# A change to a kernel

A Trainium2 kernel in raw Bass. Each change is traced through the code before it is run; then its result is given, and at the end why.

## The inputs

The reference program's inputs, by name, type and shape:

~~~text
x: float32 [32, 112, 512]
ctx_2048: float32 [32, 375, 512]
mask_BxS2_bf1: bool [32, 375]
L0_xattn_Wq: float32 [512, 512]
L0_xattn_Wk: float32 [512, 512]
L0_xattn_Wv: float32 [512, 512]
L0_xattn_Wo: float32 [512, 512]
L0_xattn_ln_gamma: float32 [512]
L0_xattn_ln_beta: float32 [512]
L0_xattn_gate: float32 [1]
~~~

## The kernel

This version passes the check below. Parts that the changes do not touch are left out, as marked.

~~~python
from contextlib import ExitStack
import concourse.bass as bass
from concourse import mybir
F32 = mybir.dt.float32
F32R = mybir.dt.float32r
U8 = mybir.dt.uint8
ALU = mybir.AluOpType
ACT = mybir.ActivationFunctionType
AX = mybir.AxisListType
B, T, S, D = 32, 112, 375, 512
HEADS, HD = 16, 32
KT = D // 128
HC = 128 // HD
ST, SP_ = 3, 125
SE = S + 1
GB = 4
GROUPS = B // GB
GN = GB * T
SLOTS = B * KT
TILES = B * T // 128
RING = 256
PAIRS = SLOTS // 2
HT = HC * T
BLK = HT // 32
NB = 6
VB = 3
XB = 4
QB = 3
SCALE = float(HD) ** -0.5
EPS = 1e-5
LOWEST = -3e38
WARM_UP = 9
PASSES = ((0, 0), (0, 1), (1, 0))
def xattn(nc, xT, x, ctx, ctxT, mask, wqT, wkT, wvT, woT, gamma, beta, gate, out, row_max):
    es = ExitStack()
    with es:
        def sb(name, shape, dt=F32):
            return es.enter_context(nc.sbuf_tensor(name, shape, dt))
        def sem(name):
            return es.enter_context(nc.semaphore(name))
        w_kvo = [sb(f"w_{w}", [128, 2, KT, D], F32R) for w in "kvo"]
        wk, wv, wo = w_kvo
        WN = KT * D
        QN = KT * T
        STAGED = 2 * GB * QN
        shared_q = sb("shared_q", [128, STAGED + QB * QN + 4 * WN])
# ... lines 47 to 53 left out
        q_kept = nc.dram_tensor("q_kept", (GROUPS, 128, GB * QN), F32, kind="Internal").ap()
        XR = 4 * KT * GN + 9 * 128
        shared_r = sb("shared_r", [128, XR], F32R)
        behind_r = nc.sbuf_base
        def cut_r(at, *shape):
            n = 1
            for k in shape:
                n *= k
            names = "abcd"[:len(shape)]
            ap = shared_r[:, at:at + n].rearrange(
                f"p ({' '.join(names)}) -> p {' '.join(names)}", **dict(zip(names, shape)))
            return at + n, ap
        at, xr = cut_r(0, 2, 2, KT, GN)
        at, cT = cut_r(0, 2, 2, KT, SE)
        at, oT = cut_r(at, 2, KT, RING)
# ... lines 69 to 75 left out
        place, at = {}, 0
# ... lines 77 to 82 left out
        XRAW = 2 * WN
        def cut_f(name):
            return shared_f[:, place[name]:place[name] + sizes[name]]
        xraw = shared_f[:, XRAW:XRAW + 2 * KT * GN].rearrange("p (g c n) -> p g c n", g=2, c=KT)
        MASK = XRAW + 2 * KT * GN
# ... lines 88 to 90 left out
        pv = cut_f("pv")
# ... lines 92 to 123 left out
        part_kept = nc.dram_tensor("part_kept", (32, HC, HT // 8), F32, kind="Internal").ap()
        share_kept = nc.dram_tensor("share_kept", (64, 32), F32, kind="Internal").ap()
        psum_all = es.enter_context(nc.psum_tensor("banks", [128, 8, 512], F32))
        bank = [psum_all[:, i, :] for i in range(8)]
        KB, VO = 6, 7
        SUMMED = B - 3
# ... lines 130 to 178 left out
        rstd_done = sem("rstd_done")
# ... lines 180 to 183 left out
        k_done = sem("k_done")
        v_mm = sem("v_mm")
        v_done = sem("v_done")
        s_mm = sem("s_mm")
        s_row = sem("s_row")
        s_out = sem("s_out")
# ... lines 190 to 195 left out
        exp_done = sem("exp_done")
        sum_half = sem("sum_half")
        sum_done = sem("sum_done")
        pv_mm = sem("pv_mm")
        pv_out = sem("pv_out")
        dsum_done = sem("dsum_done")
        rden_done = sem("rden_done")
        rspread_done = sem("rspread_done")
        o_norm = sem("o_norm")
        part_done = sem("part_done")
# ... lines 206 to 212 left out
        o_hi = sem("o_hi")
        o_done = sem("o_done")
        y_mm = sem("y_mm")
        xb_done = sem("xb_done")
# ... lines 217 to 227 left out
        wT = {"k": wkT, "v": wvT, "o": woT}
        def need(engine, s, value):
            if value > 0:
                engine.wait_ge(s, value)
        def q_bank(g, m):
            return bank[KT + (m + 2) % KT] if g else bank[m]
        def score_place(n, j):
            r = 3 * (n % 2) + j
            if r < 2:
                return (0, 1, 2, 3), (r, r, r, r)
            if r < 4:
                return (0, 1, 4, 5), (r, r, r - 2, r - 2)
            return (2, 3, 4, 5), (r - 2, r - 2, r - 2, r - 2)
        def score_view(n, j):
            banks, places = score_place(n, j)
            at = [512 * b + T * q for b, q in zip(banks, places)]
            whole = psum_all[0:SP_, 0, 0:T]
            return bass.AP(tensor=whole.tensor, offset=at[0],
                           ap=[whole.ap[0], [at[2] - at[0], 2], [512, 2], [1, T]])
        def whole(b):
            return 0 <= b < B - 1
        def pair(m):
            return 0 <= m < PAIRS
        def last_half(i):
            return pv[:, (B - 1) % 2 * HT + 2 * T * i:(B - 1) % 2 * HT + 2 * T * (i + 1)]
        def last_pair(i):
            return last_half(i).rearrange("p (c t) -> p c t", c=2)
        def pair_of(a, i):
            at = (B - 1) * T % RING
            return oT[:, a, 2 * i:2 * i + 2, at:at + T]
        x_rows = x.rearrange("b t d -> (b t) d")
        out_rows = out.rearrange("b t d -> (b t) d")
        def tile_of(b):
            return b - 1 - b // 8 if 0 <= b < B and b % 8 else None
        def tiles(b):
            return b - b // 8 if b > 0 else 0
        def pieces(b):
            at = b * T % RING
            n = min(T, RING - at)
            return [(0, at, n)] + ([(n, 0, T - n)] if n < T else [])
        def sums_of(b):
            return pv[:, b % 2 * HT:b % 2 * HT + HT].rearrange("p (c t) -> p c t", c=KT)
        def load_ctx(queue, m):
            need(queue, c_done, m - 2 * KT + 1)
            queue.dma_start(cn[:, m % (2 * KT), :], ctxT_v[m // KT, :, m % KT, :]) \
                .then_inc(ld_ctx[m % (2 * KT)], 16)
        def load_rows(queue, c):
            need(queue, stats_done, c)
            for part in (slice(0, 120), slice(120, SP_)):
                queue.dma_start(rows[part, :, :], rows_v[c, part, :, :]).then_inc(ld_rows, 16)
        @block.sync
        def _(sync):
            def load_xT(n):
                g = n % 2
                sync.dma_start(xraw[:, g, :, :], xT_v[:, :, n * GN:n * GN + GN]) \
                    .then_inc(ld_xT[g], 16)
            def load_w(w, dst):
                sync.dma_start(dst, wT[w].rearrange("(c p) n -> p c n", p=128)).then_inc(ld_w[w], 16)
            def load_x(t):
                need(sync, stored[t % XB], t // XB * 16)
                sync.dma_start(xy[:, t % XB, :], x_rows[128 * t:128 * t + 128, :]) \
                    .then_inc(ld_x[t % XB], 16)
            def store(t):
                sync.wait_ge(y_done, t + 1)
                sync.dma_start(out_rows[128 * t:128 * t + 128, :], xy[:, t % XB, :]) \
                    .then_inc(stored[t % XB], 16)
            def keep_q(n):
                sync.wait_ge(q_out, n * KT + KT)
                sync.dma_start(q_kept[n, :, :], staged[:, n % 2, :, :, :]
                               .rearrange("p b c t -> p (b c t)")).then_inc(kept[n % 2], 16)
            def load_q(c):
                if c < GB:
                    sync.wait_ge(kept[0], 16)
                if c >= QB:
                    sync.wait_ge(s_mm, 2 * (c - QB) + 2)
                sync.dma_start(qT[:, c % QB, :, :].rearrange("p c t -> p (c t)"),
                               q_kept[c // GB, :, c % GB * QN:c % GB * QN + QN]) \
                    .then_inc(ld_q[c % QB], 16)
# ... lines 306 to 343 left out
            def store_maxima(p):
                q = p % 2
                if p > 1:
                    sync.wait_ge(ld_max[q], p // 2 * 16)
                sync.wait_ge(quad_max, p + 1)
                sync.dma_start(bass.AP(
                    tensor=row_max.tensor, offset=q * 32 * HC * ST * BLK,
                    ap=[[ST * BLK, HC], [HC * ST * BLK, 32], [1, ST * BLK]]), rmax[:, q, :]) \
                    .then_inc(max_stored[q], 16)
            def load_maxima(p):
                q = p % 2
                sync.wait_ge(max_stored[q], p // 2 * 16 + 16)
                if p > 1:
                    sync.wait_ge(top_done, p - 1)
                sync.dma_start(x4[q][:, :], bass.AP(
                    tensor=row_max.tensor, offset=q * 32 * HC * ST * BLK,
                    ap=[[0, HC], [HC * ST * BLK, 32], [1, HC * ST * BLK]])).then_inc(ld_max[q], 16)
            def store_parts(b):
                need(sync, ld_parts, 16 * b)
                sync.wait_ge(part_done, b * KT + KT)
                sync.dma_start(bass.AP(tensor=part_kept.tensor, offset=0,
                                       ap=[[HT // 8, HC], [HC * HT // 8, 32], [1, HT // 8]]),
                               parts[:, :]).then_inc(parts_stored, 16)
            def load_parts(b):
                sync.wait_ge(parts_stored, 16 * b + 16)
                need(sync, whole_done, b)
                sync.dma_start(part4[:, :], part_kept.rearrange("a q k -> a (q k)")) \
                    .then_inc(ld_parts, 16)
            def store_shares(b):
                need(sync, ld_shares, 64 * b)
                sync.wait_ge(share_done, b + 1)
                sync.dma_start(share_kept.rearrange("(i r) a -> r i a", i=2),
                               share_rows[:, :].rearrange("r (i a) -> r i a", i=2)) \
                    .then_inc(shares_stored, 16)
            def load_shares(b):
                sync.wait_ge(shares_stored, 16 * b + 16)
                need(sync, o_norm, b)
                for h in range(HC):
                    sync.dma_start(rshare[HD * h:HD * h + HD, :].rearrange("p (u t) -> p u t", u=KT),
                                   bass.AP(tensor=share_kept.tensor, offset=T * h,
                                           ap=[[0, HD], [HT, KT], [1, T]])) \
                        .then_inc(ld_shares, 16)
            def summed(b):
                return 0 <= b < SUMMED
            for m in range(PAIRS):
                c, odd = divmod(m, 2)
                if summed(c - 2):
                    if odd:
                        store_shares(c - 2)
                    else:
                        store_parts(c - 2)
                store_maxima(2 * m)
# ... lines 396 to 398 left out
                if summed(c - 2):
                    if odd:
                        load_shares(c - 2)
                    else:
                        load_parts(c - 2)
                for n in (2 * m + 8, 2 * m + 9):
                    if n < SLOTS:
                        load_ctx(sync, n)
                if odd and c + 3 < B:
                    load_rows(sync, c + 3)
                if not odd:
                    if tile_of(c - 4) is not None:
                        store(tile_of(c - 4))
                    if QB <= c + 2 < B:
                        load_q(c + 2)
                if odd and tile_of(c) is not None and tile_of(c) >= XB:
                    load_x(tile_of(c))
            for t in range(tiles(B - 5), TILES):
# ... lines 417 to 420 left out
        def _(pool):
# ... lines 422 to 429 left out
            def mask_bias():
                pool.wait_ge(mask_out, 1)
                pool.tensor_scalar(maskT[0:SP_, :, :], maskT[0:SP_, :, :], -1.0, 3e38,
                                   ALU.add, ALU.mult).then_inc(mask_step, 1)
                pool.wait_ge(mask_step, 1)
                pool.tensor_scalar(maskT[0:SP_, :, :], maskT[0:SP_, :, :], 3e38, None, ALU.mult) \
                    .then_inc(mask_step, 1)
                pool.wait_ge(mask_step, 2)
            STEPS = 5
            steps = [0]
            def then(ins):
                ins.then_inc(ln_step, 1)
                steps[0] = steps[0] + 1
                pool.wait_ge(ln_step, steps[0])
            def row_statistics(c):
                P = SP_
# ... lines 446 to 452 left out
                if c > 1:
                    pool.wait_ge(s_out, (c - 1) * KT * ST)
                    pool.wait_ge(v_done, (c - 1) * ST)
                pool.tensor_tensor(rstd[:P, c % 2, :], tmp[:P, :], rs0[:P, :], ALU.mult) \
                    .then_inc(rstd_done, 1)
            def products(dst, raw, factor, s_step, s_ready):
                for k in range(KT):
                    to = dst if k == 0 else part
                    if k > 1:
                        pool.wait_ge(s_step, 2 * k - 1)
                    pool.tensor_scalar(to[:, :], raw[:, k, :], factor[:, k:k + 1], None, ALU.mult) \
                        .then_inc(s_step, 1)
                    if k > 0:
                        pool.wait_ge(s_step, 2 * k)
                        pool.tensor_tensor(dst[:, :], dst[:, :], part[:, :], ALU.add) \
                            .then_inc(s_step if k < KT - 1 else s_ready, 1)
            def context_lo(m):
                p, k = m // KT % 2, m % KT
                pool.wait_ge(c_hi, m + 1 - KT)
                pool.tensor_tensor(cT[:, p, 1, k, 0:S], cn[:, m % (2 * KT), :],
                                   cT[:, p, 0, k, 0:S].bitcast(F32), ALU.subtract) \
                    .then_inc(c_done, 1)
            def add_bias(t):
                pool.wait_ge(ld_x[t % XB], (t // XB + 1) * 16)
                pool.tensor_tensor(xy[:, t % XB, :], xy[:, t % XB, :], gbo[:, :], ALU.add) \
                    .then_inc(xb_done, 1)
            def result(t):
                pool.wait_ge(xb_done, t + 1)
                pool.wait_ge(y_out, t + 1)
                pool.tensor_tensor(xy[:, t % XB, :], xy[:, t % XB, :], gated[:, :], ALU.add) \
                    .then_inc(y_done, 1)
            def normalised(b):
                o = pv[:, b % 2 * HT:b % 2 * HT + HT]
                if b < SUMMED:
                    pool.wait_ge(ld_shares, 64 * b + 64)
                    pool.wait_ge(pv_out, b * KT + KT)
                    pool.tensor_tensor(o, o, rshare[:, :], ALU.mult).then_inc(o_norm, 1)
                else:
                    pool.wait_ge(rspread_done, b - SUMMED + 1)
                    pool.tensor_tensor(o, o, rspread[:, :], ALU.mult).then_inc(o_norm, 1)
            def low_half(b):
                pool.wait_ge(o_hi, b + 1)
                for t, at, n in pieces(b):
                    last = pool.tensor_tensor(oT[:, 1, :, at:at + n], sums_of(b)[:, :, t:t + n],
                                              oT[:, 0, :, at:at + n].bitcast(F32), ALU.subtract)
                last.then_inc(o_done, 1)
            def sum_chunks(p):
                q, h = p % NB, p % 2
                pool.wait_ge(exp_done, p * ST + 2)
                if p - 2 < SUMMED * KT:
                    need(pool, part_done, p - 1)
                else:
                    pool.wait_ge(pv_mm, p - 1)
                pool.tensor_tensor(psum[0:SP_, h, :], prob[0:SP_, q, 0, :], prob[0:SP_, q, 1, :],
                                   ALU.add).then_inc(sum_half, 1)
                pool.wait_ge(sum_half, p + 1)
                pool.wait_ge(exp_done, p * ST + 3)
                pool.tensor_tensor(psum[0:SP_, h, :], psum[0:SP_, h, :], prob[0:SP_, q, 2, :],
                                   ALU.add).then_inc(sum_done, 1)
            def slot_pair(m):
                c, odd = divmod(m, 2)
                if m == 0:
                    mask_bias()
                if pair(m - 2):
                    sum_chunks(2 * m - 4)
                    sum_chunks(2 * m - 3)
                if not odd and m >= 0:
                    if c > 2:
                        normalised(c - 3)
# ... lines 522 to 524 left out
                    if m == PAIRS - 2:
                        normalised(B - 3)
                    if c + 1 < B and c > 0:
                        row_statistics(c + 1)
                if odd and tile_of(c - 3) is not None:
                    result(tile_of(c - 3))
                if m == PAIRS - 2:
# ... lines 532 to 551 left out
            for w in "kvo":
                pool.wait_ge(w_done[w], KT)
            for q in range(NB):
                pool.memset(prob[96:128, q, :, :], LOWEST).then_inc(low_done, 1)
            pool.wait_ge(q_out, GROUPS * KT)
            for q in range(2):
                pool.memset(psum[96:128, q, :], 0.0).then_inc(low_done, 1)
            pool.wait_ge(low_done, NB + 2)
            pool.wait_ge(c_done, KT)
            for m in range(-1, PAIRS):
# ... lines 562 to 573 left out
        def _(act):
            def load_x0(k):
                act.dma_start(xraw[:, 0, k, :], xT_v[:, k, 0:GN]).then_inc(ld_x0[k], 16)
            load_x0(0)
            act.wait_ge(ident_step, 2)
            act.activation(tmp[:, :], half[:, :], ACT.Copy)
            for k in range(1, KT):
                load_x0(k)
            for k in range(KT):
                act.wait_ge(ld_wq[k], 16)
                act.activation(wq[:, 0, k, :], raw_q[:, k, :], ACT.Copy).then_inc(wq_hi, 1)
            act.wait_ge(ld_const, 48)
            act.activation(gat[:, :], gat[:, :], ACT.Tanh).then_inc(gate_done, 1)
            def q_group(n):
                if n > 1:
                    act.wait_ge(kept[n % 2], n // 2 * 16)
                for m in range(KT):
                    act.wait_ge(q_mm, n * KT + m + 1)
                    act.activation(staged[:, n % 2, :, m, :], q_bank(n % 2, m)[:, 0:GN]
                                   .rearrange("p (b t) -> p b t", t=T), ACT.Copy).then_inc(q_out, 1)
            def context_hi(m):
                c, k = divmod(m, KT)
                act.wait_ge(ld_ctx[m % (2 * KT)], (m // (2 * KT) + 1) * 16)
                if k == 0 and c > 1:
                    act.wait_ge(k_mm, (c - 1) * KT)
                    act.wait_ge(v_mm, (c - 1) * ST)
                act.activation(cT[:, c % 2, 0, k, 0:S], cn[:, m % (2 * KT), :], ACT.Copy) \
                    .then_inc(c_hi, 1)
            def weight_hi(w, raw, dst):
                for k in range(KT):
                    if w == "o":
                        act.wait_ge(ld_w[w], 16)
                    else:
                        act.wait_ge(centred[w], k + 1)
                    act.activation(dst[:, 0, k, :], raw[:, k, :], ACT.Copy).then_inc(w_hi[w], 1)
            q_group(0)
            q_group(1)
            weight_hi("o", raw_o, wo)
            weight_hi("k", raw_k, wk)
            q_group(2)
            weight_hi("v", raw_v, wv)
            q_group(3)
            act.wait_ge(bv_mm, 1)
            act.activation(bv[:, :], bv_bank, ACT.Copy, scale=float(D)).then_inc(bv_out, 1)
            q_group(4)
            q_group(5)
            act.wait_ge(bo_mm, 1)
            act.activation(gbo[:, :], bo_bank, ACT.Copy, scale=gat[:, 0:1]) \
                .then_inc(bo_out, 1)
            q_group(6)
            q_group(7)
            def scores_out(n):
                c, u = divmod(n, KT)
                act.wait_ge(s_mm, n // 2 + 1)
                if u == 0:
                    act.wait_ge(rstd_done, c + 1)
                if n == 0:
                    act.wait_ge(mask_step, 2)
                if n < NB:
                    act.wait_ge(low_done, n + 1)
                for j in range(ST):
                    act.activation(prob[0:SP_, n % NB, j, :]
                                   .rearrange("p (a h t) -> p a h t", a=2, h=2),
                                   score_view(n, j), ACT.Identity,
                                   bias=maskT[0:SP_, j, c:c + 1],
                                   scale=rstd[0:SP_, c % 2, j:j + 1]).then_inc(s_out, 1)
            def exponential(n):
                for j in range(ST):
                    act.wait_ge(sub_done, n * ST + j + 1)
                    act.activation(prob[0:SP_, n % NB, j, :], prob[0:SP_, n % NB, j, :],
                                   ACT.Exp, scale=SCALE).then_inc(exp_done, 1)
            def k_out(n):
                act.wait_ge(k_mm, n + 1)
                act.activation(kT[:, n % 2, :], bank[KB][:, 0:SE], ACT.Copy).then_inc(k_done, 1)
            def v_out(c, j, b=VO):
                act.wait_ge(v_mm, c * ST + j + 1)
                if j == 0:
                    act.wait_ge(rstd_done, c + 1)
                act.activation(v_sb[0:SP_, c % VB, j, :], bank[b][0:SP_, :], ACT.Copy,
                               scale=rstd[0:SP_, c % 2, j:j + 1]).then_inc(v_done, 1)
            def high_half(b):
                act.wait_ge(o_norm, b + 1)
                need(act, y_mm, (b * T - RING + T - 1) // 128 + 1)
                for t, at, n in pieces(b):
                    last = act.activation(oT[:, 0, :, at:at + n], sums_of(b)[:, :, t:t + n], ACT.Copy)
                last.then_inc(o_hi, 1)
            def gated_out(t, at=VO):
                act.wait_ge(y_mm, t + 1)
                need(act, y_done, t)
                act.activation(gated[:, :], bank[at], ACT.Copy, scale=gat[:, 0:1]) \
                    .then_inc(y_out, 1)
            def last_high(i):
                act.wait_ge(last_norm, i + 1)
                act.activation(pair_of(0, i), last_pair(i), ACT.Copy).then_inc(last_hi, 1)
            def weighted_out(p, b=KB):
                act.wait_ge(pv_mm, p + 2)
                if p == (B - 2) * KT:
                    act.wait_ge(dsum_done, 1)
                if p % KT == 0 and p > KT:
                    act.wait_ge(o_done, p // KT - 1)
                if p < SUMMED * KT:
                    act.wait_ge(sum_done, p + 2)
                    at = p % 8 * T
                    act.activation(pv[:, at:at + 2 * T], bank[b][:, 0:2 * T], ACT.Copy) \
                        .then_inc(pv_out, 2)
                    return
                to_pv = place["pv"] + p % 8 * T
                step = place["den"] + p % 4 * T - to_pv
                dst = shared_f[:, to_pv:to_pv + 2 * step] \
                    .rearrange("p (a n) -> p a n", a=2)[:, :, 0:2 * T]
                act.activation(dst, bank[b][:, 0:4 * T].rearrange("p (a n) -> p a n", a=2),
                               ACT.Copy).then_inc(pv_out, 2)
            def first_out(m):
                c, odd = divmod(m, 2)
                if not odd:
                    v_out(c, 0)
                elif c < B - 1:
                    v_out(c, 2)
                else:
                    gated_out(tile_of(c - 3))
            def second_out(m):
                c, odd = divmod(m, 2)
                if not odd:
                    v_out(c, 1)
                if odd and c < B - 1 and tile_of(c - 3) is not None:
                    gated_out(tile_of(c - 3))
            def slot_pair(m):
                c, odd = divmod(m, 2)
                if pair(m - 2):
                    exponential(2 * m - 3)
                if pair(m):
                    second_out(m)
                if pair(m - 3):
                    weighted_out(2 * m - 6)
                if pair(m):
                    scores_out(2 * m)
                if pair(m):
                    scores_out(2 * m + 1)
                if pair(m + 1):
                    k_out(2 * m + 2)
                if not odd and c > 2:
                    high_half(c - 3)
                if pair(m + 1):
                    first_out(m + 1)
                if m == PAIRS - 2:
                    high_half(B - 3)
                if m == -1:
                    act.wait_ge(mask_mm, 1)
                    act.activation(maskT[0:SP_, :, :],
                                   bank[3][0:SP_, 0:ST * B].rearrange("p (j b) -> p j b", j=ST),
                                   ACT.Copy).then_inc(mask_out, 1)
                for n in (2 * m + 6, 2 * m + 7):
                    if n < SLOTS:
                        context_hi(n)
                if pair(m + 1):
                    k_out(2 * m + 3)
                if pair(m - 1) and m < PAIRS - 1:
                    exponential(2 * m - 2)
            for m in range(-1, PAIRS):
                slot_pair(m)
            v_out(B - 1, 2)
            exponential(SLOTS - 4)
            weighted_out(SLOTS - 6)
            gated_out(TILES - 3, 1)
            high_half(B - 2)
            exponential(SLOTS - 3)
            exponential(SLOTS - 2)
            exponential(SLOTS - 1)
            gated_out(TILES - 2)
            last_high(0)
            last_high(1)
        @block.vector
        def _(dve):
            def split(src, hi, lo, s_hi, count, s_done):
                dve.tensor_copy(hi, src).then_inc(s_hi, 1)
                dve.wait_ge(s_hi, count)
                dve.tensor_tensor(lo, src, hi.bitcast(F32), ALU.subtract).then_inc(s_done, 1)
            for k in range(KT):
# ... lines 752 to 757 left out
                dve.tensor_tensor(xr[:, 0, 1, k, :], xraw[:, 0, k, :],
                                  xr[:, 0, 0, k, :].bitcast(F32), ALU.subtract) \
                    .then_inc(x0_done if k < KT - 1 else xr_done, 1)
            def x_group(n):
                i, g = divmod(n, 2)
                dve.wait_ge(ld_xT[g], (i + g) * 16)
                if n > 1:
                    dve.wait_ge(q_mm, (n - 1) * KT)
                split(xraw[:, g, :, :], xr[:, g, 0, :, :], xr[:, g, 1, :, :], xr_hi, n, xr_done)
            def statistics(c):
                dve.wait_ge(ld_rows, (c + 1) * 32)
                need(dve, rstd_done, c - 1)
                need(dve, stats_done, c)
                for j in range(ST):
                    dve.bn_stats(stats[0:SP_, j, :], rows[0:SP_, j, :]).then_inc(bn_step, 1)
                dve.wait_ge(bn_step, (c + 1) * ST)
                for j in range(ST):
                    last = dve.bn_aggr(mv[0:SP_, c % 2, j, :], stats[0:SP_, j, :])
                last.then_inc(stats_done, 1)
            def weight_lo(w, raw, dst):
                for k in range(KT):
                    dve.wait_ge(w_hi[w], k + 1)
                    dve.tensor_tensor(dst[:, 1, k, :], raw[:, k, :], dst[:, 0, k, :].bitcast(F32),
                                      ALU.subtract).then_inc(w_done[w], 1)
            def scaled_sum(w, raw, dst):
                dve.wait_ge(ld_w[w], 16)
                dve.tensor_scalar(dst[:, :], raw[:, 0, :], gam[:, 0:1], None, ALU.mult) \
                    .then_inc(sum_ready[w], 1)
                for k in range(1, KT):
                    dve.wait_ge(sum_ready[w], k)
                    dve.scalar_tensor_tensor(dst[:, :], raw[:, k, :], gam[:, k:k + 1], dst[:, :],
                                             ALU.mult, ALU.add).then_inc(sum_ready[w], 1)
            def centre(w, raw):
                dve.wait_ge(mean_mm[w], 1)
                if w == "v":
                    dve.wait_ge(b_ready, 1)
                for k in range(KT):
                    dve.scalar_tensor_tensor(raw[:, k, :], raw[:, k, :], gam[:, k:k + 1],
                                             mean_bank[w], ALU.mult, ALU.subtract) \
                        .then_inc(centred[w], 1)
# ... lines 798 to 822 left out
            def maxima_of(p):
                return bank[KB if p == SLOTS - 4 else 4 + p % 2][:, 0:HT]
            def join_maxima(p):
                dve.wait_ge(ld_max[p % 2], (p // 2 + 1) * 16)
                dve.tensor_reduce(top[:, p % 2, :], x4[p % 2][:, :].rearrange("p (a k) -> p k a", k=BLK),
                                  AX.X, ALU.max).then_inc(top_done, 1)
            def spread_maximum(p):
                dve.wait_ge(top_done, p + 1)
                dve.transpose(maxima_of(p).rearrange("p (k a) -> p k a", a=32),
                              top[:, p % 2, :].unsqueeze(2).to_broadcast([128, BLK, 32])) \
                    .then_inc(spread_done, 1)
            def quadrant_maxima(n):
                need(dve, max_stored[n % 2], n // 2 * 16)
                for j in range(ST):
                    dve.wait_ge(s_out, n * ST + j + 1)
                    last = dve.tensor_reduce(
                        rmax[:, n % 2, BLK * j:BLK * j + BLK],
                        prob[:, n % NB, j, :].rearrange("p (k a) -> p k a", a=32),
                        AX.X, ALU.max, apply_transpose=True)
                last.then_inc(quad_max, 1)
            def subtract_maximum(p):
                dve.wait_ge(spread_done, p + 1)
                for j in range(ST):
                    dve.tensor_tensor(prob[0:SP_, p % NB, j, :], prob[0:SP_, p % NB, j, :],
                                      maxima_of(p)[0:SP_, :], ALU.subtract).then_inc(sub_done, 1)
            def partial_sums(p):
                dve.wait_ge(sum_done, p + 1)
                if p % KT == 0:
                    need(dve, parts_stored, p // KT * 16)
                u = p % KT
                dve.tensor_reduce(parts[:, BLK * u:BLK * u + BLK],
                                  psum[:, p % 2, :].rearrange("p (k a) -> p k a", a=32),
                                  AX.X, ALU.add, apply_transpose=True).then_inc(part_done, 1)
            def shares(b):
                dve.wait_ge(ld_parts, 16 * b + 16)
                n = KT * BLK
                dve.tensor_reduce(whole_sum[:, 0:n], part4[:, :].rearrange("p (q k) -> p k q", q=HC),
                                  AX.X, ALU.add).then_inc(whole_done, 1)
                dve.wait_ge(whole_done, b + 1)
                dve.reciprocal(whole_sum[:, 0:n], whole_sum[:, 0:n]).then_inc(share_step, 1)
                dve.wait_ge(share_step, b + 2)
                need(dve, shares_stored, 16 * b)
                dve.transpose(share_rows[:, :], whole_sum[:, :]).then_inc(share_done, 1)
            def normalise(b):
                dve.wait_ge(pv_out, b * KT + KT)
                dve.tensor_reduce(dsum[:, :], den.rearrange("p (k a) -> p k a", a=32), AX.X, ALU.max,
                                  apply_transpose=True).then_inc(dsum_done, 1)
                dve.wait_ge(dsum_done, b - SUMMED + 1)
                dve.reciprocal(rden[:, :], dsum[:, :]).then_inc(rden_done, 1)
                dve.wait_ge(rden_done, b - SUMMED + 1)
                need(dve, o_norm, b)
                dve.transpose(rspread[:, :].rearrange("p (k a) -> p k a", a=32),
                              rden[:, :].unsqueeze(2).to_broadcast([128, BLK, 32])) \
                    .then_inc(rspread_done, 1)
            def half_divide(i):
                lo, hi = i * BLK // 2, (i + 1) * BLK // 2
                dve.wait_ge(pv_mm, SLOTS - 2 + 2 * i)
                dve.tensor_reduce(dsum[:, lo:hi], half_den[i][:, 0:2 * T]
                                  .rearrange("p (k a) -> p k a", a=32), AX.X, ALU.max,
# ... lines 882 to 885 left out
                if i == 0:
                    dve.wait_ge(o_norm, B - 1)
                    dve.wait_ge(o_done, B - 1)
                dve.transpose(rspread[:, 32 * lo:32 * hi].rearrange("p (k a) -> p k a", a=32),
                              rden[:, lo:hi].unsqueeze(2).to_broadcast([128, hi - lo, 32])) \
# ... lines 891 to 894 left out
            def last_low(i):
                dve.wait_ge(last_hi, i + 1)
                dve.tensor_tensor(pair_of(1, i), last_pair(i), pair_of(0, i).bitcast(F32),
                                  ALU.subtract).then_inc(last_done[i], 1)
            def last_result():
                dve.wait_ge(xb_done, TILES)
                dve.wait_ge(y_mm, TILES)
                dve.wait_ge(y_done, TILES - 1)
                y = xy[:, (TILES - 1) % XB, :]
                dve.scalar_tensor_tensor(y, bank[1], gat[:, 0:1], y, ALU.mult, ALU.add) \
                    .then_inc(y_done, 1)
            def slot_pair(m):
                c, odd = divmod(m, 2)
                if odd and c + 2 < B and c + 2 > 2:
                    statistics(c + 2)
                if m == 0:
                    statistics(2)
                if m == PAIRS - 2:
                    normalise(B - 3)
                if odd and 0 <= c - 2 < SUMMED:
                    shares(c - 2)
                if pair(m - 1):
                    join_maxima(2 * m - 2)
                    join_maxima(2 * m - 1)
                quadrant_maxima(2 * m)
                quadrant_maxima(2 * m + 1)
                if pair(m - 1):
                    spread_maximum(2 * m - 2)
                    spread_maximum(2 * m - 1)
                    subtract_maximum(2 * m - 2)
                    subtract_maximum(2 * m - 1)
                for p in (2 * m - 4, 2 * m - 3):
                    if 0 <= p < SUMMED * KT:
                        partial_sums(p)
            for m in range(PAIRS - 1):
                slot_pair(m)
            join_maxima(SLOTS - 4)
            dve.wait_ge(pv_out, SLOTS - 6)
            spread_maximum(SLOTS - 4)
            subtract_maximum(SLOTS - 4)
# ... lines 935 to 952 left out
        def _(pe):
            def product(dst, pairs, start=True, stop=True):
                for k, (l, m) in enumerate(pairs):
                    last = pe.matmul(dst, l, m, start=(start and k == 0),
                                     stop=(stop and k == len(pairs) - 1))
                return last
            def q_group(n):
                pe.wait_ge(xr_done, n + 1)
                for m in range(KT):
                    if n > 1:
                        pe.wait_ge(q_out, (n - 2) * KT + m + 1)
                    if n == 2 and m == 3:
                        pe.wait_ge(centred["k"], KT)
                    if n == 4 and m == 3:
                        pe.wait_ge(bv_out, 1)
                    if n == 3 and m == 3:
                        pe.wait_ge(centred["v"], KT)
                    if n == 6 and m == 3:
                        pe.wait_ge(bo_out, 1)
                    for k in range(KT):
                        for e, (a, c) in enumerate(PASSES):
                            last = q_pass(n % 2, k, m, a, c, e)
                    last.then_inc(q_mm, 1)
            def q_pass(g, k, m, a, c, e):
                return pe.matmul(q_bank(g, m)[:, 0:GN],
                                 wq[:, a, k, 128 * m:128 * m + 128], xr[:, g, c, k, :],
                                 start=(k == 0 and e == 0),
                                 stop=(k == KT - 1 and e == len(PASSES) - 1))
            def mean(w, total, behind_q):
                pe.wait_ge(sum_ready[w], KT)
                pe.wait_ge(q_out, behind_q)
                pe.matmul(mean_bank[w], mean_w[:, :], total[:, :], start=True, stop=True) \
                    .then_inc(mean_mm[w], 1)
            def beta_through_v():
                pe.wait_ge(b_ready, 1)
                pe.wait_ge(q_out, 3 * KT)
                for m in range(KT):
                    last = pe.matmul(bv_bank[:, m:m + 1], sum_b[:, 128 * m:128 * m + 128],
                                     ones[:, 0:1], start=True, stop=True)
                last.then_inc(bv_mm, 1)
            def beta_through_o():
                pe.wait_ge(bo_ready, 1)
                pe.wait_ge(q_out, 5 * KT)
                pe.matmul(bo_bank, mean_w[:, :], gated[:, :], start=True, stop=True) \
                    .then_inc(bo_mm, 1)
            def first_q_group():
                for k in range(KT):
                    for e, (a, c) in enumerate(((0, 0), (1, 0), (0, 1))):
                        if e == 0:
                            pe.wait_ge(x0_hi, k + 1)
                            pe.wait_ge(wq_hi, k + 1)
                        elif e == 1:
                            pe.wait_ge(wq_done, k + 1)
                        elif k < KT - 1:
                            pe.wait_ge(x0_done, k + 1)
                        else:
                            pe.wait_ge(xr_done, 1)
                        for m in range(KT):
                            last = q_pass(0, k, m, a, c, e)
                            if k == KT - 1 and e == len(PASSES) - 1:
                                last.then_inc(q_mm, 1)
            pe.wait_ge(ident_done, 3)
            for _ in range(WARM_UP):
                pe.matmul(bank[7][:, 0:128], ident[:, :], ident[:, :], start=True, stop=True)
            first_q_group()
            q_group(1)
            mean("k", sum_k, KT)
            q_group(2)
            mean("v", sum_v, 2 * KT)
            q_group(3)
            beta_through_v()
            q_group(4)
            q_group(5)
            beta_through_o()
            for n in range(6, GROUPS):
                q_group(n)
            def project_k(n):
                c, u = divmod(n, KT)
                if u == 0:
                    pe.wait_ge(c_done, (c + 1) * KT)
                    pe.wait_ge(pad_done, c % 2 + 1)
                    if n == 0:
                        for w in "kvo":
                            pe.wait_ge(w_done[w], KT)
                if n % 2:
                    pe.wait_ge(k_done, n)
                else:
                    need(pe, k_done, n)
                    need(pe, pv_out, n - 6)
                product(bank[KB][:, 0:SE],
                        [(wk[:, a, k, 128 * u:128 * u + 128], cT[:, c % 2, d, k, :])
                         for k in range(KT) for a, d in PASSES]).then_inc(k_mm, 1)
            def project_v(c, j):
                if c == 0 and j == 0:
                    pe.wait_ge(q_out, GROUPS * KT)
                if j == 0:
                    need(pe, y_out, tiles(c - 4))
                need(pe, v_done, c * ST + j)
                product(bank[VO][0:SP_, :],
                        [(cT[:, c % 2, d, k, SP_ * j:SP_ * j + SP_], wv[:, a, k, :])
                         for k in range(KT) for a, d in PASSES]).then_inc(v_mm, 1)
            def output(b, behind_v, at=VO):
                pe.wait_ge(o_done, b + 1)
                pe.wait_ge(v_done, behind_v)
                at_row = 128 * tile_of(b) % RING
                product(bank[at],
                        [(oT[:, a, k, at_row:at_row + 128], wo[:, d, k, :])
                         for k in range(KT) for a, d in PASSES]).then_inc(y_mm, 1)
            def last_output():
                pe.wait_ge(y_out, TILES - 2)
                for i in range(2):
                    pe.wait_ge(last_hi, i + 1)
                    for a, d in ((0, 0), (0, 1), (1, 0)):
                        if a == 1:
                            pe.wait_ge(last_done[i], 1)
                        for k in (2 * i, 2 * i + 1):
                            last = pe.matmul(bank[1], oT[:, a, k, RING - 128:RING], wo[:, d, k, :],
                                             start=(k + a + d == 0), stop=(k == KT - 1 and a == 1))
                last.then_inc(y_mm, 1)
            def scores(n):
                c, u = divmod(n, KT)
                pe.wait_ge(k_done, n + 1)
                if u == 0:
                    pe.wait_ge(ld_q[c % QB], (c // QB + 1) * 16)
                if n % 2 == 0:
                    need(pe, s_out, n * ST)
                for j in range(ST):
                    banks, places = score_place(n, j)
                    if n % 2 == 0 and j == 2:
                        need(pe, sub_done, (n - 2) * ST)
                    if n % 2 and j == 1:
                        pe.wait_ge(s_row, n // 2 + 1)
                    for h in range(HC):
                        part = slice(HD * h, HD * h + HD)
                        last = pe.matmul(bank[banks[h]][0:SP_, T * places[h]:T * places[h] + T],
                                         kT[part, n % 2, SP_ * j:SP_ * j + SP_],
                                         qT[part, c % QB, u, :], start=True, stop=True)
                    if n % 2 == 0 and j == 1:
                        last.then_inc(s_row, 1)
                if n % 2:
                    last.then_inc(s_mm, 1)
            def weighted(p, j, dst):
                c, u = divmod(p, KT)
                for h in range(HC):
                    col = HD * (HC * u + h)
                    last = pe.matmul(dst[HD * h:HD * h + HD, :], v_sb[0:SP_, c % VB, j, col:col + HD],
                                     prob[0:SP_, p % NB, j, T * h:T * h + T],
                                     start=(j == 0), stop=(j == ST - 1))
                return last
            def denominator(term, dst, start, stop):
                for h in range(HC):
                    last = pe.matmul(dst[HD * h:HD * h + HD, :], ones[0:SP_, :],
                                     term[0:SP_, T * h:T * h + T], start=start, stop=stop)
                return last
            def weighted_sums(p, to):
                pe.wait_ge(v_done, (p // KT + 1) * ST)
                pe.wait_ge(exp_done, (p + 2) * ST)
                for q in range(2):
                    for j in range(ST):
                        last = weighted(p + q, j, to[:, q * T:q * T + T])
                if p < SUMMED * KT:
                    last.then_inc(pv_mm, 2)
                    return
                for q in range(2):
                    pe.wait_ge(sum_done, p + q + 1)
                    denominator(psum[:, q, :], to[:, (2 + q) * T:(3 + q) * T], True, True) \
                        .then_inc(pv_mm, 1)
            def last_weighted_sums(p):
                q, i = p % 2, p % KT // 2
                at = slice(q * T, q * T + T)
                for j in range(ST):
                    pe.wait_ge(exp_done, p * ST + j + 1)
                    weighted(p, j, half_bank[i][:, at])
                    last = denominator(prob[:, p % NB, j, :], half_den[i][:, at],
                                       j == 0, j == ST - 1)
                last.then_inc(pv_mm, 1)
            def transpose_mask():
                pe.wait_ge(mask_f_done, 1)
                for j in range(ST):
                    last = pe.transpose(bank[3][0:SP_, B * j:B * j + B],
                                        mask_f[0:B, SP_ * j:SP_ * j + SP_], ident[0:B, 0:B])
                last.then_inc(mask_mm, 1)
            def slot_pair(m):
                c, odd = divmod(m, 2)
                project_k(2 * m)
                if not odd:
                    project_v(c, 0)
                elif c < B - 1:
                    project_v(c, 2)
                else:
                    output(c - 3, c * ST + 2)
                if m == 0:
                    transpose_mask()
                project_k(2 * m + 1)
                if not odd:
                    project_v(c, 1)
                if odd and c < B - 1 and tile_of(c - 3) is not None:
                    output(c - 3, c * ST + ST)
                if pair(m - 3):
                    pe.wait_ge(k_done, 2 * m + 2)
                    weighted_sums(2 * m - 6, bank[KB])
                if m == 0:
                    pe.wait_ge(mask_out, 1)
                scores(2 * m)
                scores(2 * m + 1)
            pe.wait_ge(q_out, (GROUPS - 1) * KT + 2)
            for m in range(PAIRS):
                slot_pair(m)
            pe.wait_ge(y_out, TILES - 3)
            project_v(B - 1, 2)
            pe.wait_ge(sub_done, (SLOTS - 3) * ST)
            weighted_sums(SLOTS - 6, bank[KB])
            pe.wait_ge(s_out, SLOTS * ST)
            output(B - 3, B * ST - 1, 1)
            pe.wait_ge(v_done, B * ST)
            last_weighted_sums(SLOTS - 4)
            last_weighted_sums(SLOTS - 3)
            output(B - 2, B * ST)
            pe.wait_ge(pv_out, SLOTS - KT)
            last_weighted_sums(SLOTS - 2)
            last_weighted_sums(SLOTS - 1)
            last_output()
def kernel(x, ctx_2048, mask_BxS2_bf1, L0_xattn_Wq, L0_xattn_Wk, L0_xattn_Wv, L0_xattn_Wo,
           L0_xattn_ln_gamma, L0_xattn_ln_beta, L0_xattn_gate):
    import numpy as np
    import concourse.bacc as bacc
    from concourse.bass_utils import run_bass_kernel_spmd
    x = np.ascontiguousarray(x)
    arrays = {
        "in_xT": np.ascontiguousarray(x.reshape(B * T, D).T),
        "in_x": x,
        "in_ctx": np.ascontiguousarray(ctx_2048),
        "in_ctxT": np.ascontiguousarray(np.asarray(ctx_2048).transpose(0, 2, 1)),
        "in_mask": np.ascontiguousarray(mask_BxS2_bf1).view(np.uint8),
        "in_wqT": np.ascontiguousarray(np.asarray(L0_xattn_Wq).T),
        "in_wkT": np.ascontiguousarray(np.asarray(L0_xattn_Wk).T),
        "in_wvT": np.ascontiguousarray(np.asarray(L0_xattn_Wv).T),
        "in_woT": np.ascontiguousarray(np.asarray(L0_xattn_Wo).T),
        "in_gamma": np.ascontiguousarray(np.asarray(L0_xattn_ln_gamma).reshape(KT, 128).T),
        "in_beta": np.ascontiguousarray(np.asarray(L0_xattn_ln_beta).reshape(KT, 128).T),
        "in_gate": np.ascontiguousarray(L0_xattn_gate),
    }
    nc = bacc.Bacc("TRN2", target_bir_lowering=False, num_devices=1)
    args = [nc.dram_tensor(n, a.shape, mybir.dt.from_np(a.dtype), kind="ExternalInput").ap()
            for n, a in arrays.items()]
    out = nc.dram_tensor("out", (B, T, D), F32, kind="ExternalOutput").ap()
    row_stats = nc.dram_tensor("row_stats", (B, 2 * S), F32, kind="Internal").ap()
    xattn(nc, *args, out, row_stats)
    return run_bass_kernel_spmd(nc, [arrays], core_ids=[0]).results[0]["out"]
~~~

## The check

Each version is built for the chip and then run in the instruction-level simulator with its race detector on. The run must end, and the outputs must be finite and agree with the reference within bounds. A version can fail by a data race, a semaphore race, a deadlock, NaN or inf, wrong values, a read of memory that it has not written, or a refusal by the build. The simulator fills memory that was never written with NaN and refuses most reads of bytes that still belong to an earlier tile.

## Change 1, to the kernel above

~~~diff
--- before.py
+++ after.py
@@ -625,6 +625,8 @@
             def scores_out(n):
                 c, u = divmod(n, KT)
                 act.wait_ge(s_mm, n // 2 + 1)
+                if n >= NB:
+                    act.wait_ge(sum_done, min(n - NB + 1, SLOTS - KT))
                 if u == 0:
                     act.wait_ge(rstd_done, c + 1)
                 if n == 0:
@@ -665,18 +667,17 @@
             def last_high(i):
                 act.wait_ge(last_norm, i + 1)
                 act.activation(pair_of(0, i), last_pair(i), ACT.Copy).then_inc(last_hi, 1)
+            def batch_out(b):
+                act.wait_ge(pv_mm, b * KT + KT)
+                need(act, o_done, b - 1)
+                act.activation(pv[:, b % 2 * HT:b % 2 * HT + HT], bank[KB][:, 0:HT], ACT.Copy) \
+                    .then_inc(pv_out, KT)
             def weighted_out(p, b=KB):
                 act.wait_ge(pv_mm, p + 2)
                 if p == (B - 2) * KT:
                     act.wait_ge(dsum_done, 1)
                 if p % KT == 0 and p > KT:
                     act.wait_ge(o_done, p // KT - 1)
-                if p < SUMMED * KT:
-                    act.wait_ge(sum_done, p + 2)
-                    at = p % 8 * T
-                    act.activation(pv[:, at:at + 2 * T], bank[b][:, 0:2 * T], ACT.Copy) \
-                        .then_inc(pv_out, 2)
-                    return
                 to_pv = place["pv"] + p % 8 * T
                 step = place["den"] + p % 4 * T - to_pv
                 dst = shared_f[:, to_pv:to_pv + 2 * step] \
@@ -703,7 +704,9 @@
                     exponential(2 * m - 3)
                 if pair(m):
                     second_out(m)
-                if pair(m - 3):
+                if odd and 0 < c <= SUMMED:
+                    batch_out(c - 1)
+                if 2 * m - 6 >= SUMMED * KT:
                     weighted_out(2 * m - 6)
                 if pair(m):
                     scores_out(2 * m)
@@ -1026,6 +1029,10 @@
             beta_through_o()
             for n in range(6, GROUPS):
                 q_group(n)
+            def evicted(n):
+                if n - 6 > SUMMED * KT:
+                    return n - 6
+                return (n // KT - 1) * KT
             def project_k(n):
                 c, u = divmod(n, KT)
                 if u == 0:
@@ -1034,11 +1041,9 @@
                     if n == 0:
                         for w in "kvo":
                             pe.wait_ge(w_done[w], KT)
-                if n % 2:
-                    pe.wait_ge(k_done, n)
-                else:
-                    need(pe, k_done, n)
-                    need(pe, pv_out, n - 6)
+                need(pe, k_done, n)
+                if n % 2 == 0:
+                    need(pe, pv_out, evicted(n))
                 product(bank[KB][:, 0:SE],
                         [(wk[:, a, k, 128 * u:128 * u + 128], cT[:, c % 2, d, k, :])
                          for k in range(KT) for a, d in PASSES]).then_inc(k_mm, 1)
@@ -1104,15 +1109,19 @@
                     last = pe.matmul(dst[HD * h:HD * h + HD, :], ones[0:SP_, :],
                                      term[0:SP_, T * h:T * h + T], start=start, stop=stop)
                 return last
+            def weighted_batch(b):
+                pe.wait_ge(v_done, b * ST + ST)
+                for p in range(b * KT, b * KT + KT):
+                    pe.wait_ge(exp_done, p * ST + ST)
+                    for j in range(ST):
+                        last = weighted(p, j, bank[KB][:, p % KT * T:p % KT * T + T])
+                last.then_inc(pv_mm, KT)
             def weighted_sums(p, to):
                 pe.wait_ge(v_done, (p // KT + 1) * ST)
                 pe.wait_ge(exp_done, (p + 2) * ST)
                 for q in range(2):
                     for j in range(ST):
                         last = weighted(p + q, j, to[:, q * T:q * T + T])
-                if p < SUMMED * KT:
-                    last.then_inc(pv_mm, 2)
-                    return
                 for q in range(2):
                     pe.wait_ge(sum_done, p + q + 1)
                     denominator(psum[:, q, :], to[:, (2 + q) * T:(3 + q) * T], True, True) \
@@ -1148,7 +1157,10 @@
                     project_v(c, 1)
                 if odd and c < B - 1 and tile_of(c - 3) is not None:
                     output(c - 3, c * ST + ST)
-                if pair(m - 3):
+                if odd and 0 < c <= SUMMED:
+                    pe.wait_ge(k_done, 2 * m + 2)
+                    weighted_batch(c - 1)
+                if 2 * m - 6 >= SUMMED * KT:
                     pe.wait_ge(k_done, 2 * m + 2)
                     weighted_sums(2 * m - 6, bank[KB])
                 if m == 0:
~~~

### Trace

1. The hunks, in order.
 - `scores_out` (ACT) gains a wait on `sum_done`, guarding the `prob` ring.
 - `batch_out(b)` is new on ACT. It copies `bank[KB][:, 0:HT]` to `pv` and adds 4 to `pv_out`. The `SUMMED` branch of `weighted_out` goes, with its `sum_done` wait.
 - ACT `slot_pair` runs `batch_out(c - 1)` on odd pairs, 0 < c <= 29, and `weighted_out` only from p = 116.
 - `evicted(n)` and `project_k` change the `pv_out` wait of even n. The `k_done` wait becomes common to both parities.
 - `weighted_batch(b)` is new on PE. It puts four slots in bank 6, columns 0 to 447, and adds 4 to `pv_mm`. The `SUMMED` branch of `weighted_sums` goes.
 - PE `slot_pair` runs `weighted_batch(c - 1)` on odd pairs and `weighted_sums` from p = 116.

2. Constants: SLOTS 128, PAIRS 64, KT 4, ST 3, NB 6, SUMMED * KT = 116, HT 448. Batches b = 0..28 run at m = 2b+3 (3, 5, ..., 59). `weighted_sums` runs at m = 61, 62, 63 for p = 116, 118, 120, then at the tail for 122. `pv_mm` is 29 * 4 = 116 after the batches, then 118, 120, 122, 124. ACT's conditions are the same, so `pv_out` is also 116 before `weighted_out(116)`. The readers `pv_out >= 120` (`normalise(29)`), `SLOTS - 6` = 122 and `SLOTS - KT` = 124 meet the same totals as before. `sum_chunks(118)` waits for `pv_mm` 117, which the first increment of `weighted_sums(116)` gives.

3. Bank 6: is `project_k` ordered behind the eviction of the last weighted sums? For n = 4c and n = 4c+2, up to 122, the last batch issued is c-2, at m = 2c-1, and its eviction brings `pv_out` to 4(c-1). `return (n // KT - 1) * KT` gives that number: n = 8 gives 4, n = 60 gives 56, n = 120 and 122 give 116. At n = 4 and 6 it gives 0, and no batch has run. For n = 124 the last writer is `weighted_sums(116)`, and 118 is needed; `n - 6` is 118. For n = 126, 120 is needed and given. Every trip matches exactly.

4. In the other direction, the batch overwrites what `k_out(2m+1)` reads. `pe.wait_ge(k_done, 2 * m + 2)` stands before `weighted_batch`, and that is the count after `k_out(2m+1)`, so no collision arises. `project_k` with odd n still waits for `k_done >= n`; `need` drops only n = 0.

5. Accumulation: each `weighted(p, j, ...)` starts at j = 0 and stops at j = 2, for four quadrants. The Trainium skill's PSUM page says that a starting matmul clears the written-bits of the whole bank in the quadrants it writes, and leaves the data. Slot p finishes all three j before slot p+1 starts, so the cleared bits belong only to finished groups. The output ends at column 448, inside one 512-column bank. All four quadrants are written, so ACT's read of 128 partitions by 448 columns reads written bytes. Column `p % KT * T` matches the old `p % 8 * T` within `pv` half `b % 2`.

6. The `prob` ring. Batch b reads slots 2m-6..2m-3 at odd m. `scores_out(2m)` and `(2m+1)` overwrite slots 2m-6 and 2m-5. They wait for `s_mm >= m+1`, incremented by `scores(2m+1)`, issued behind the batch; the TensorE page says matmuls complete in program order. At even m from 4 to 60 the overwritten slots 2m-6 and 2m-5 belong to the batch run at m-1. Example: m = 6 overwrites 6 and 7, read at m = 5 by batch 1 (4..7). PE is covered.

7. Does Pool still read `prob` when ACT overwrites it? The removed wait was `sum_done >= 2m-4`, taken just before `scores_out(2m)`. The new one is `n - NB + 1`: 2m-5 for n = 2m, which covers slot 2m-6, and 2m-4 for the next. First trip n = 6 waits for 1. At n = 127 it waits for 122; the cap of 124 is never reached. At n = 126 the wait is for `sum_done` 121, from `sum_chunks(120)` at Pool pair 62, which needs `pv_mm` 119 from PE pair 62. ACT is then in pair 63, so nothing circles.

8. `pv` halves: `batch_out(b)` overwrites batch b-2. `need(act, o_done, b - 1)` means `low_half(b-2)` has finished, and that follows `high_half(b-2)` and `normalised(b-2)`. The old wait, `p // KT - 1` at p = 4b, was the same count at the same pair, m = 2b+3. ACT's `high_half(b-2)` was issued at m = 2b+2. The Pool call to `low_half` is in left-out lines of `slot_pair`, but its required count and deadline do not move.

9. The batch now waits for a later exponential. Can it hang? At m = 3 it needs `exp_done` 12, slot 3; in general slot 2m-3. ACT issues `exponential(2m-3)` first in pair m. It needs `sub_done` of slot 2m-3, from DVE pair m-1, which needs `s_out` of slots 2m-2 and 2m-1, from ACT and PE pair m-1. The end of ACT pair m-1 needs `k_mm` 2m+2 and, for odd m, `v_mm` for `v_out(c, 2)`. PE issues `project_k(2m+1)` and `project_v(c, 2)` before the batch. Before `batch_out`, `gated_out` needs `y_mm` from `output(c-3)`, also before the batch. `scores(2m)` at j = 2 already needed the same `sub_done`. No edge returns to the batch.

10. Further around that loop, DVE pair m-1 takes `ld_max` for slots 2m-4 and 2m-3, served from pair m-2 maxima. The printed SP stores and share loads of that pair rest on pair m-2 or earlier, and on `partial_sums` and `sum_chunks`; none waits for `pv_mm` below p = 118. Part of SP's pair is left out, but it needs nothing new.

11. The `v_sb` ring of three: batch c-1 at m = 2c+1 reads slot (c-1)%3. The overwrite of batch c-1 is `v_out(c+2, 0)`, behind `project_v(c+2, 0)` at PE pair 2c+4, later in PE order. `v_done >= 3b+3` is met by `v_out(b, 2)`, issued in ACT pair 2b.

12. Waits lost on PE at even pairs: `exp_done`, `v_done` and `k_done >= 2m+2`. `scores` waits for `k_done >= n+1`, `s_out >= n*ST` and `sub_done` itself, and `project_v` for `v_done`. Nothing leaned on the removed ones. At ACT, between the old `sum_done` place and the new one only `pv` is written, guarded in step 8.

13. Operands: ACT reads fp32 PSUM and writes fp32 SBUF, legal, and `KT` is an ordinary compute increment. Each of these semaphores still has a single incrementing engine (`pv_mm` PE, `pv_out` ACT). `evicted` is defined before its use.

14. Weighing: no fault was found. The riskiest new access is the four-slot batch in bank 6 shared with `project_k`. It is closed by `need(pe, pv_out, evicted(n))` on one side and `pe.wait_ge(k_done, 2 * m + 2)` on the other; the `prob` reuse is closed by the new `sum_done` wait. The version is forecast to pass, with remaining doubt in the left-out lines.

Verdict before the run: it passes the check (chance of passing: 91 in 100).

### Result

The version passed the check. It also gave the right result on a Trainium2 chip.

## Why change 1 passed

A near version failed with a data race:

~~~text
RaceCondition: Single-core race (core 0)
WRITE(shared_q) without proper synchronization with prior op READ(shared_q) which is Pool instruction #68, but this WRITE is only synchronized with Pool instructions through #67.
Prior Instruction I-1946 :  PL TensorTensor wait:S[part_done]>=1 out=[dt.float32@shared_f_set+6704:[[8160, 125], [1, 448]]] in=[dt.float32@shared_q_set+7616:[[13120, 125], [1, 448]], dt.float32@shared_q_set+8064:[[13120, 125], [1, 448]]] op=AluOpType.add  update:S[sum_half]++1
[cut]
~~~

From that version to this one:

~~~diff
--- before.py
+++ after.py
@@ -626,4 +626,6 @@
                 c, u = divmod(n, KT)
                 act.wait_ge(s_mm, n // 2 + 1)
+                if n >= NB:
+                    act.wait_ge(sum_done, min(n - NB + 1, SLOTS - KT))
                 if u == 0:
                     act.wait_ge(rstd_done, c + 1)
@@ -668,5 +670,4 @@
             def batch_out(b):
                 act.wait_ge(pv_mm, b * KT + KT)
-                act.wait_ge(sum_done, b * KT + 2)
                 need(act, o_done, b - 1)
                 act.activation(pv[:, b % 2 * HT:b % 2 * HT + HT], bank[KB][:, 0:HT], ACT.Copy) \
@@ -1032,5 +1033,5 @@
                 if n - 6 > SUMMED * KT:
                     return n - 6
-                return (n // KT - 1) * KT if n % KT == 0 else (n // KT - 1) * KT
+                return (n // KT - 1) * KT
             def project_k(n):
                 c, u = divmod(n, KT)
~~~

The easiest place to break is reuse of the six-slot `prob` ring. ACT's `scores_out(n)` overwrites slot n-6, which Pool's `sum_chunks(n - 6)` reads, and `s_mm`, which PE increments, does not cover that read on every pair. The kernel before the change was protected by `act.wait_ge(sum_done, p + 2)`, taken just ahead of `scores_out` on every pair from m = 3 to m = 60; from m = 61 its `pv_mm` wait stood behind the `sum_done` waits of `weighted_sums`. This change removes it and puts `act.wait_ge(sum_done, min(n - NB + 1, SLOTS - KT))` in `scores_out`.

The near version had only `act.wait_ge(sum_done, b * KT + 2)` in `batch_out`, which runs on odd pairs. At m = 3 that asks for 2, so slots 0 and 1 are released. At m = 4 no batch runs, so nothing printed orders `scores_out(8)` behind `sum_chunks(2)`.

The message fits. `S[part_done]>=1` is `need(pool, part_done, p - 1)` with p = 2. The inputs at 7616 and 8064 are 448 apart, chunks 0 and 1, and the update is `sum_half`. The write's own line is cut; it is likely `scores_out(8)`. The new wait asks for 3 there, which comes after both adds of slot 2.

The rule, from the code and the message, is that each overwrite must be ordered behind that slot's last reader on every engine.

Bank 6 is kept right by `need(pe, pv_out, evicted(n))` and `pe.wait_ge(k_done, 2 * m + 2)`.

The trace in hindsight. The forecast was right. Step 7 decided it: it asked whether Pool still reads `prob`, and its counts hold on recount (1 at n = 6, 122 at n = 127, the cap of 124 unused). Steps 3, 4 and 9 closed bank 6 and the hang. Steps 8 and 10 leaned on left-out lines of Pool's `slot_pair` and of SP's loop over the pairs; the pass settles that doubt for the simulator, and the correct chip run is separate evidence.

To carry over. When per-pair work on a ring is batched and a wait goes with it, list every engine that reads the ring and check that each overwrite, on odd and even pairs alike, still waits for that slot's last reader.
